# Three graph-network layers with attention, neighbour quantiles and layer normalisation

A Trainium2 kernel in Tile, and a series of changes to it. Each change is traced through the code, then its result is given.

For each batch `b`, five lanes (`front`, `pairs`, `graph`, `gather`, `sort`) record their operations in `Order` instead of emitting them; each record holds an engine, a modelled cost, the earlier operations whose regions it overlaps, and the tiles it names. `issue` then plays the records through a model of the five engines with `clock`, `coming`, `ready` and `held`, giving the tiles of each tag their slots in turn. Every operation is stored with its modelled start `t`, emitted in the order of `sorted(order)`, and pinned behind the previous operation of its engine. The framework derives all waits from that emitted order, so a write has to be emitted before the reads that need it. PE fills PSUM banks, ACT and DVE empty them into SBUF, and a final count over `M3` sets `flag`, which selects a dense fallback.

## The inputs

The reference program's inputs, by name, type and shape:

~~~text
x: float32 [32, 512, 64]
adj: float32 [32, 512, 512]
nodemask: bool [32, 512]
L1_gnn_weight: float32 [4, 1, 64, 64]
L1_gnn_bias: float32 [1, 1, 64]
L2_gnn_att_W: float32 [128, 1]
L2_gnn_att_b: float32 [1]
L3_gnn_W1: float32 [64, 128]
L3_gnn_b1: float32 [128]
L3_gnn_W2: float32 [128, 64]
L3_gnn_b2: float32 [64]
~~~

## The kernel

This version passes the check below. Parts that the changes do not touch are left out, as marked.

~~~python
from contextlib import ExitStack
import itertools
import concourse.bass as bass
import concourse.tile as tile
from concourse import mybir
from concourse._compat import with_exitstack
F32 = mybir.dt.float32
F16 = mybir.dt.float16
BF16 = mybir.dt.bfloat16
I32 = mybir.dt.int32
I16 = mybir.dt.int16
U8 = mybir.dt.uint8
AF = mybir.ActivationFunctionType
OP = mybir.AluOpType
AX = mybir.AxisListType
PSUM = bass.MemoryType.PSUM
DRAM = bass.MemoryType.DRAM
P = 128
EPS = 1e-5
TINY = 1e-15
BIG = 512.0
PAD = 16384.0
K = 24
UP = [512] * 5 + [492, 456, 400, 328, 248, 168, 60, 60, 28, 28, 16, 16] + [8] * 7 + [0]
LO = [512, 506, 498, 484, 460, 410, 346, 270, 190, 124, 66, 4, 2] + [0] * 12
HW = [256] * 8 + [164, 124, 84] + [30] * 5 + [8] * 8
GROUPS = [range(0, 2), range(2, 4), range(4, 6), range(6, 8), range(8, 11), range(11, 24)]
OFF = [0]
for _h in HW:
    OFF.append(OFF[-1] + _h)
TOT = OFF[-1]
TAUS = [(0.25, 0.25), (0.5, 0.5), (0.75, 0.25)]
def needed():
    mmax = [max([1] + [s + 1 for s in range(K) if p < UP[s]]) for p in range(512)]
    mmin = [max([1] + [s + 1 for s in range(K) if p < LO[s]]) for p in range(512)]
    rk = {m: {x for q in (1, 2, 3) for x in (q * (m - 1) // 4, -(-q * (m - 1) // 4))} for m in range(1, K + 1)}
    out = []
    for r in range(K):
        cols = [c for c in range(256)
                if any(r in rk[m] for p in (2 * c, 2 * c + 1) for m in range(mmin[p], mmax[p] + 1))]
        out.append((min(cols), max(cols) + 1) if cols else (0, 0))
    return out
# ... lines 43 to 58 left out
def hull(a, b):
    return b if a[0] >= a[1] else a if b[0] >= b[1] else (min(a[0], b[0]), max(a[1], b[1]))
def network():
    live, out = needed(), []
    for lay in reversed(layers()):
        ol = []
        for a, b, w in lay:
            na, nb = ((x[0], min(x[1], w)) for x in (live[a], live[b]))
            na, nb = (x if x[0] < x[1] else (0, 0) for x in (na, nb))
            if na == nb == (0, 0):
                continue
# ... lines 70 to 77 left out
def group(items, over=60):
    items = sorted(items)
    left, res = list(range(len(items))), []
    while left:
        cand = None
        for x, y in itertools.combinations(left, 2):
# ... lines 84 to 86 left out
            run, cur = [x], items[x][0]
            while True:
                cur = tuple(c + v for c, v in zip(cur, d))
                f = [z for z in left if items[z][0] == cur]
# ... lines 91 to 108 left out
def plan(flip):
    base = [2 * TOT, TOT] if flip else [0, TOT]
    plane, out = [0] * K, []
    for lay in network():
        mx, mn, cp, flip = [], [], [], []
        for a, b, w, na, nb, back in lay:
            x, y = base[plane[a]] + OFF[a], base[plane[b]] + OFF[b]
            if nb[1] > nb[0]:
                z = base[1 - plane[b]] + OFF[b]
                mx.append(((x, y, z), nb[0], nb[1], w))
                if back:
                    cp.append(((y, z), nb[0], nb[1], w))
                else:
                    flip.append(b)
            if na[1] > na[0]:
# ... lines 124 to 128 left out
class Order:
    ENGINES = ("PE", "DVE", "ACT", "POOL", "SP")
    HOP = 0.1
    def __init__(self, nc, tc):
        self.nc, self.tc = nc, tc
        self.on = False
        self.lane, self.batch = "", 0
        self.ops, self.tiles, self.tags, self.seen, self.masks, self.groups = [], {}, {}, {}, {}, {}
    def tile(self, pool, shape, dtype, name, bufs=1, tag=None):
        tag = f"{self.lane}_{tag or name}"
        if not self.on:
            return pool.tile(shape, dtype, tag=tag, name=name)
        t = pool.tile(shape, dtype, tag=tag, name=f"{self.lane}_{name}", bufs=bufs)
        turn = self.tags.setdefault(tag, [0, bufs])
        self.tiles[t.tensor.name] = [tag, turn[0], 0]
        turn[0] += 1
        return t
    def region(self, a):
        pitch = a.ap[0][0]
        p, o = divmod(a.offset, pitch)
        key = (o, tuple(a.ap[1:]))
        m = self.masks.get(key)
        if m is None:
            dims = [d for d in a.ap[1:] if d[0]]
            m = 1
            for step, n in sorted(dims):
                if m.bit_length() == step and m + 1 == 1 << step:
                    m = (1 << step * n) - 1
                else:
                    one, m = m, 0
                    for i in range(n):
                        m |= one << (step * i)
            m <<= o
            self.masks[key] = m
        return a.tensor.name, p, p + a.ap[0][1], m
    def op(self, engine, issue, tail, fn, outs, ins, table=None):
        if not self.on:
            fn()
            return
        i = len(self.ops)
        deps, names = {}, set()
        for a, write in [(a, False) for a in ins] + [(a, True) for a in outs]:
            if a is None or not isinstance(a, bass.AP) or a.space == DRAM:
                continue
            name, p0, p1, m = self.region(a)
            if name in self.tiles:
                names.add(name)
            elif name not in self.seen and not write:
                continue
            w, r = self.seen.setdefault(name, ([], []))
            for e in w:
                if e[2] & m and e[0] < p1 and p0 < e[1]:
                    deps[e[3]] = True
            if write:
                for e in r:
                    if e[2] & m and e[0] < p1 and p0 < e[1]:
                        deps.setdefault(e[3], False)
                for k in (w, r):
                    for e in k:
                        if p0 <= e[0] and e[1] <= p1:
                            e[2] &= ~m
                    k[:] = [e for e in k if e[2]]
                w.append([p0, p1, m, i])
            else:
                r.append([p0, p1, m, i])
        if engine == "PE":
            name, p0, p1, _ = self.region(outs[0])
            g = self.groups.setdefault(name, [])
            for e in g:
                if e[0] < p1 and p0 < e[1]:
                    deps.setdefault(e[2], False)
            g[:] = [e for e in g if not (p0 <= e[0] and e[1] <= p1)] + [(p0, p1, i)]
        deps.pop(i, None)
        for n in names:
            self.tiles[n][2] += 1
        self.ops.append((engine, issue, tail, fn, deps, names, (self.lane, self.batch), table))
    def due(self, period, stage):
        end, depth, longest = [0.0] * len(self.ops), [0.0] * len(self.ops), {}
        for i, (e, issue, tail, _, deps, _, where, _) in enumerate(self.ops):
            t = 0.0
            for d, full in deps.items():
                if self.ops[d][6] == where:
                    t = max(t, self.after(d, i, end[d], full))
            depth[i] = t
            end[i] = t + issue
            longest[where] = max(longest.get(where, 0.0), t + issue)
        key = []
        for i, o in enumerate(self.ops):
            (lane, b), (lo, hi) = o[6], stage[o[6][0]]
            key.append(period * (b + lo + (hi - lo) * depth[i] / longest[o[6]]))
        return key
    def after(self, d, i, end, full):
        a, b = self.ops[d], self.ops[i]
        if a[0] == b[0]:
            return end + (a[2] if full and a[0] != "PE" else 0.0)
        return end + a[2] + self.HOP
    def issue(self, period, stage):
        import heapq
        ops, n = self.ops, len(self.ops)
        key = self.due(period, stage)
        succ, need = [[] for _ in ops], [0] * n
        for i, o in enumerate(ops):
            need[i] = len(o[4])
            for d, full in o[4].items():
                succ[d].append((i, full))
        free = {tag: [0.0] * turn[1] for tag, turn in self.tags.items()}
# ... lines 235 to 237 left out
        given, last = set(), {}
        clock = {e: 0.0 for e in self.ENGINES}
        coming, ready = {e: [] for e in self.ENGINES}, {e: [] for e in self.ENGINES}
        at = [0.0] * n
        table = None
        for i in range(n):
            if not need[i]:
                heapq.heappush(coming[ops[i][0]], (0.0, i))
        order = []
        while len(order) < n:
            best = None
            for e in self.ENGINES:
                t = clock[e] if ready[e] else max(clock[e], coming[e][0][0]) if coming[e] else None
                if t is not None and (best is None or t < best[0]):
                    best = (t, e)
            assert best, "nothing can go on"
            t, e = best
            clock[e] = t
            while coming[e] and coming[e][0][0] <= t:
                i = heapq.heappop(coming[e])[1]
                heapq.heappush(ready[e], (key[i], i))
            i = heapq.heappop(ready[e])[1]
            engine, issue, tail, fn, deps, names, where, tab = ops[i]
            wait = None
            for name in names - given:
                tag, k, _ = self.tiles[name]
                if turn[tag] != k or not free[tag] or free[tag][0] > t:
                    wait = (tag, free[tag][0] if turn[tag] == k and free[tag] else None)
                    break
            if wait:
                if wait[1] is not None:
                    heapq.heappush(coming[e], (wait[1], i))
                else:
                    held[wait[0]].append(i)
                continue
            for name in names - given:
                tag = self.tiles[name][0]
                heapq.heappop(free[tag])
                turn[tag] += 1
                given.add(name)
                for j in held[tag]:
                    heapq.heappush(coming[ops[j][0]], (max(t, at[j]), j))
                held[tag] = []
            switch = tab is not None and tab != table
            if switch:
                table = tab
            end = t + issue + (1.28 if switch else 0.0)
            clock[e] = end
            order.append((t, len(order), i, table if switch else None))
            for name in names:
                left[name] -= 1
                last[name] = max(last.get(name, 0.0), end + tail + self.HOP)
                if not left[name]:
                    tag = self.tiles[name][0]
                    heapq.heappush(free[tag], last[name])
                    for j in held[tag]:
                        heapq.heappush(coming[ops[j][0]], (max(t, at[j]), j))
                    held[tag] = []
            for j, full in succ[i]:
                at[j] = max(at[j], self.after(i, j, end, full))
                need[j] -= 1
                if not need[j]:
                    heapq.heappush(coming[ops[j][0]], (at[j], j))
        self.on = False
        before = {}
        for _, _, i, tab in sorted(order):
            e, fn = ops[i][0], ops[i][3]
            if tab == "exp":
                before[e] = self.pin(self.nc.scalar.preload_act_table_set("natural_log_exp_and_others"), before.get(e))
            before[e] = self.pin(fn(), before.get(e))
        self.span = max(clock.values()), order
    def pin(self, ins, before):
        if before is not None:
            self.tc.add_manual_dep(ins.ins, before.name,
                                   mybir.DependencyInfo(mybir.DependencyClass.NoSync, mybir.DependencyReason.DATA),
                                   reason="order")
        return ins.ins
@with_exitstack
def tile_adj_resnorm(ctx: ExitStack, tc: tile.TileContext, x, adj, nodemask, w1k, b1k, att_w, att_b,
                     w1, b1, w2, b2, out):
    nc = tc.nc
    B, N, D = x.shape
    T = N // P
    KO = w1k.shape[0]
    HID = w1.shape[1]
    CG = 4
    QC = D // 4
    ROWS = 64
    NF = D + 4
    OB = [0, 512, 896, 1152, 1280]
    H2 = N // 2
    const = ctx.enter_context(tc.tile_pool(name="const", bufs=1))
    dram = ctx.enter_context(tc.tile_pool(name="dram", bufs=1, space=DRAM))
    pools = {}
    seq = Order(nc, tc)
    def width(a):
        n = 1
        for d in a.ap[1:]:
            n *= d[1]
        return n
    def vec(f, out, ins, one=False, scalars=(), reads=None, **kw):
        n = width(reads if reads is not None else out)
        tiles = [out] + list(ins)
        rate = 1.04e-3
        if not any(a.space == PSUM for a in tiles):
            half = all(a.dtype in (F16, BF16) for a in tiles)
            if one:
                rate = 0.26e-3 if half else 0.52e-3
            elif half:
                rate = 0.52e-3
        sc = [a for a in scalars if isinstance(a, bass.AP)]
        seq.op("DVE", 0.07 + n * rate + 0.065 * len(sc), 0.085, f, [out], list(ins) + sc)
    def tt(out, a, b, op):
        vec(lambda: nc.vector.tensor_tensor(out, a, b, op=op), out, [a, b])
    def ts(out, a, s1, s2, op0, op1=None):
        kw = {} if op1 is None else {"op1": op1}
        vec(lambda: nc.vector.tensor_scalar(out, a, s1, s2, op0=op0, **kw), out, [a], True, (s1, s2))
    def stt(out, a, s, b, op0, op1):
        vec(lambda: nc.vector.scalar_tensor_tensor(out, a, s, b, op0=op0, op1=op1), out, [a, b], False, (s,))
    def cp(out, a):
        vec(lambda: nc.vector.tensor_copy(out, a), out, [a], True)
    def recip(out, a):
        vec(lambda: nc.vector.reciprocal(out, a), out, [a])
    def reduce(out, a, op):
        vec(lambda: nc.vector.tensor_reduce(out, a, axis=AX.X, op=op), out, [a], reads=a)
    def act(out, a, f, bias=None, scale=1.0, accum_out=None):
        kw = {k: v for k, v in (("bias", bias), ("accum_out", accum_out)) if v is not None}
        n = width(out)
        table = "exp" if f in (AF.Ln, AF.Exp) else "sig" if f in (AF.Sigmoid, AF.Tanh) else None
        seq.op("ACT", 0.12 + n * 0.83e-3 + (0.09 if isinstance(bias, bass.AP) else 0.0) + (0.2 if accum_out is not None else 0.0),
             0.08, lambda: nc.scalar.activation(out, a, f, scale=scale, **kw), [out, accum_out], [a, bias], table)
    def mm(out, w, a, start, stop):
        n = width(a)
        if a.dtype == F32:
            t = max(0.115, n * 0.95e-3)
        else:
            t = max(0.03, n * (0.25e-3 if out.ap[0][1] == D else 0.45e-3))
        seq.op("PE", t, 0.2, lambda: nc.tensor.matmul(out, w, a, start=start, stop=stop), [out], [w, a])
    def tr(out, a, ident):
        seq.op("PE", 0.13 if a.dtype == F32 else 0.06, 0.2, lambda: nc.tensor.transpose(out, a, ident), [out], [a, ident])
    def dma(out, a):
        seq.op("SP", 0.06, 4.0, lambda: nc.sync.dma_start(out, a), [out], [a])
    BANKS = {"front": 2, "pairs": 2, "graph": 1, "gather": 1, "sort": 2}
    def bank(dtype=F32):
        return seq.tile(pools["ps"], [P, 512 if dtype == F32 else 1024], dtype, "bank", bufs=BANKS.get(seq.lane, 2))
    diff = const.tile([P, P], I32, name="diff")
    nc.gpsimd.iota(diff, pattern=[[1, P]], base=0, channel_multiplier=-1)
    identf = const.tile([P, P], F32, name="identf")
    ts(identf, diff, 0.0, None, op0=OP.is_equal)
    identb = const.tile([P, P], F16, name="identb")
    nc.vector.tensor_copy(identb, identf)
    UC = const.tile([P, N], F16, name="UC")
    nc.gpsimd.memset(UC, 2.0)
    ts(UC[:, :P], diff, 0.0, 2.0, op0=OP.is_gt, op1=OP.mult)
    tt(UC[:, :P], UC[:, :P], identb, op=OP.add)
    onesP = const.tile([P, P], F16, name="onesP")
    nc.gpsimd.memset(onesP, 1.0)
    ii = const.tile([P, N], I32, name="ii")
    nc.gpsimd.iota(ii, pattern=[[1, 2], [2, H2]], base=0, channel_multiplier=0)
    iotap = const.tile([P, N], F16, name="iotap")
    nc.vector.tensor_copy(iotap, ii)
    ic = const.tile([P, T], I32, name="ic")
    nc.gpsimd.iota(ic, pattern=[[1, 2], [2 * P, 2]], base=0, channel_multiplier=2)
    posc = const.tile([P, T], F32, name="posc")
    nc.vector.tensor_copy(posc, ic)
    nc.gpsimd.iota(ic, pattern=[[-P, T]], base=N - 1, channel_multiplier=-1)
    iotr = const.tile([P, T], F32, name="iotr")
    nc.vector.tensor_copy(iotr, ic)
    nc.gpsimd.iota(ic[:, 0:1], pattern=[[0, 1]], base=0, channel_multiplier=1)
    part = const.tile([P, 1], F32, name="part")
    nc.vector.tensor_copy(part, ic[:, 0:1])
    ks = const.tile([P, K], I32, name="ks")
    nc.gpsimd.iota(ks, pattern=[[1, K]], base=0, channel_multiplier=0)
    kf = const.tile([P, K], F32, name="kf")
    nc.vector.tensor_copy(kf, ks)
    tb = const.tile([P, K], F32, name="tb")
    ts(tb, kf, part, PAD, op0=OP.is_ge, op1=OP.mult)
    pads = const.tile([P, K, D], F16, name="pads")
    nc.vector.tensor_copy(pads, tb.unsqueeze(2).to_broadcast([P, K, D]))
    acc = const.tile([P, K], F32, name="acc")
    nc.vector.memset(acc, 0.0)
    tn = const.tile([P, K], F32, name="tn")
    tau = const.tile([P, 1], F32, name="tau")
# ... lines 421 to 429 left out
    tabw = const.tile([P, K, D], F16, name="tabw")
    nc.vector.tensor_copy(tabw, acc.unsqueeze(2).to_broadcast([P, K, D]))
    wk = const.tile([P, KO * D // P, D], F32, name="wk")
    nc.sync.dma_start(wk, w1k.rearrange("k u c o -> (k u c) o").rearrange("(g p) o -> p g o", p=P))
    def rows(src, n, name):
        t = const.tile([P, n], F32, name=name)
        nc.sync.dma_start(t, bass.AP(tensor=src.tensor, offset=src.offset, ap=[[0, P], [1, n]]))
        return t
    bias1 = rows(b1k, D, "bias1")
# ... lines 439 to 441 left out
    w1s = const.tile([D, HID], F32, name="w1s")
    nc.sync.dma_start(w1s, w1)
    b1s = const.tile([HID, 1], F32, name="b1s")
    nc.sync.dma_start(b1s, b1.rearrange("(h u) -> h u", u=1))
    w2s = const.tile([HID, D], F32, name="w2s")
    nc.sync.dma_start(w2s, w2)
    nm8 = const.tile([B, N], U8, name="nm8")
    nc.sync.dma_start(nm8, nodemask)
    nmf = const.tile([B, N], F32, name="nmf")
    nc.vector.tensor_copy(nmf, nm8)
    nmask = const.tile([P, T, B], F32, name="nmask")
    with tc.tile_pool(name="ps_0", bufs=1, space=PSUM) as ps:
        pm = ps.tile([P, 512], F32, name="pm")
        for t in range(T):
            nc.tensor.transpose(pm[:, t * B:(t + 1) * B], nmf[:, t * P:(t + 1) * P], identf[:B, :B])
        nc.vector.tensor_copy(nmask, pm[:, :T * B].rearrange("p (t b) -> p t b", b=B))
    xs = dram.tile([B, N, D], F32, name="xs")
    M3 = const.tile([P, B, T], F32, name="M3")
    def diag(a):
        a = a.rearrange("p t n -> p (t n)")
        return bass.AP(tensor=a.tensor, offset=a.offset, ap=[list(a.ap[0]), [N + P, T], [1, P]])
    def bc(a, n=D):
        return a.unsqueeze(2).to_broadcast([P, T, n])
    def col(name):
        return seq.tile(pools["small"], [P, T], F32, name, 2)
    def wide(name):
        return seq.tile(pools["small"], [P, T, D], F32, name)
    def bn_stats(out, a):
        vec(lambda: nc.vector.bn_stats(out, a), out, [a], reads=a)
    def bn_aggr(out, a):
        vec(lambda: nc.vector.bn_aggr(out, a), out, [a])
    def newton(y, v, n=1):
        w = col("w")
        for _ in range(n):
            tt(w, v, y, op=OP.mult)
            stt(w, w, -0.5, y, op0=OP.mult, op1=OP.mult)
            stt(y, w, 1.5, y, op0=OP.add, op1=OP.mult)
        return y
    def rsqrt(v, name):
        y = col(name)
        act(y, v, AF.Ln)
        act(y, y, AF.Exp, scale=-0.5)
        return newton(y, v)
    def rsqrt_bits(v, name):
        y = col(name)
        ts(y.bitcast(I32), v.bitcast(I32), -0.5, float(0x5F3759DF), op0=OP.mult, op1=OP.add)
        return newton(y, v, 3)
    def layernorm(dst, z):
        st = seq.tile(pools["small"], [P, T, nc.vector.BN_STATS_DIM], F32, "st", 2)
        mv = seq.tile(pools["small"], [P, T, nc.vector.BN_AGGR_DIM], F32, "mv", 2)
        for t in range(T):
            bn_stats(st[:, t, :], z[:, t, :])
        for t in range(T):
            bn_aggr(mv[:, t, :], st[:, t, :])
        var = col("var")
        ts(var, mv[:, :, 1], EPS, None, op0=OP.add)
        rs = rsqrt(var, "rs")
        for t in range(T):
            ts(dst[:, t, :], z[:, t, :], mv[:, t, 0:1], rs[:, t:t + 1], op0=OP.subtract, op1=OP.mult)
    def rowsum(a, b, name):
        pr = wide("pr")
        tt(pr, a, b, op=OP.mult)
        s = seq.tile(pools["small"], [P, T], F32, name, 2)
        reduce(s, pr, OP.add)
        return s
    def split(x3):
        x3h = seq.tile(pools["keep"], [P, 3, T, D], BF16, "x3h", 2)
        rem = wide("rem")
        cp(x3h[:, 0], x3)
        tt(rem, x3, x3h[:, 0], op=OP.subtract)
        cp(x3h[:, 1], rem)
        tt(rem, rem, x3h[:, 1], op=OP.subtract)
        cp(x3h[:, 2], rem)
        return x3h
    def load(b):
        A = seq.tile(pools["loads"], [P, T, N], F32, "A", 1)
        dma(A, adj[b].rearrange("(t p) j -> p t j", p=P))
        xa = XA[:, b % 2]
        dma(xa[:, :, :D], x[b].rearrange("(t p) d -> p t d", p=P))
        return A, xa
    def transposed(A):
        AT = seq.tile(pools["at"], [P, T, N], F32, "AT", 2)
        for j in range(T):
            pt = bank()
            for t in range(T):
                tr(pt[:, t * P:(t + 1) * P], A[:, t, j * P:(j + 1) * P], identf)
            act(AT[:, j, :], pt, AF.Copy)
        return AT
    def graph(nm, AT, m3, res):
        gm = pools["gm"]
        nbT = seq.tile(gm, [P, T, N], F16, "nbT", 1)
        ts(nbT, AT, 0.0, None, op0=OP.is_gt)
        tt(diag(nbT), diag(nbT), identb.unsqueeze(1).to_broadcast([P, T, P]), op=OP.is_gt)
        m = bank()[:, :T]
        for t in range(T):
            for k in range(T):
                mm(m[:, t:t + 1], nbT[:, k, t * P:(t + 1) * P], onesP[:, 0:1], start=(k == 0), stop=(k == T - 1))
        mi = seq.tile(pools["small"], [P, T], I32, "mi", 2)
# ... lines 540 to 549 left out
        v = seq.tile(gm, [P, T, N], F16, "v", 1)
        for t in range(T):
            pt = bank()
            for k in range(T):
                mm(pt[:, k * P:], nbT[:, k, t * P:(t + 1) * P], UC[:, :N - k * P], start=(k == 0), stop=(k == T - 1))
            act(v[:, t, :], pt, AF.Abs, bias=c[:, t:t + 1])
            ts(v[:, t, :], v[:, t, :], skip[:, t:t + 1], -1.0, op0=OP.is_equal, op1=OP.mult)
        V = seq.tile(gm, [P, T, N], F16, "V", 1)
# ... lines 558 to 569 left out
    def order(b, res):
        gm = pools["gm"]
        V = res["V"]
# ... lines 573 to 580 left out
        for t in range(T):
            junk = seq.tile(gm, [P, N], F16, "junk", 1)
# ... lines 583 to 585 left out
        perm = seq.tile(gm, [P, T, N], F16, "perm", 1, "nbT")
# ... lines 587 to 591 left out
        rr = seq.tile(pools["keep"], [P, N], F16, "rr", 3)
        act(rr, pt, AF.Copy)
        VP = seq.tile(gm, [P, T, N], F16, "VP", 1, "v")
# ... lines 595 to 599 left out
        slot = seq.tile(pools["keep"], [P, T, N], F16, "slot", 2)
# ... lines 601 to 608 left out
        ohm = seq.tile(pools["keep"], [P, N], F16, "ohm", 3)
        ts(ohm, pt, part, None, op0=OP.is_equal)
        res["slots"] = slot, ohm, rr
    def stage_graph(b, res):
        graph(nmask[:, :, b], res["AT"], M3[:, b, :], res)
        order(b, res)
    def front(b, res):
        A, xa = load(b)
        mid = pools["mid"]
        AT = transposed(A)
        res["AT"] = AT
        def amul(rhs, n):
            pt = bank()[:, :T * n].rearrange("p (t n) -> p t n", n=n)
            for t in range(T):
                for j in range(T):
                    mm(pt[:, t, :], AT[:, j, t * P:(t + 1) * P], rhs[:, j, :],
                                     start=(j == 0), stop=(j == T - 1))
            return pt
# ... lines 627 to 635 left out
        R = seq.tile(mid, [P, T, KO * D], F32, "R", 1)
# ... lines 637 to 660 left out
        RT = seq.tile(mid, [P, KO * D // P, N], F32, "RT", 1)
# ... lines 662 to 675 left out
        FL = FLS[:, b % 2]
        layernorm(FL[:, :, :D], z)
        res["FL"] = FL
    def pairs(b, res):
        mid = pools["mid"]
        AT, FL = res["AT"], res["FL"]
# ... lines 682 to 736 left out
        FT = seq.tile(mid, [NF, 3, N], F32, "FT", 1)
# ... lines 738 to 742 left out
        ob = seq.tile(mid, [P, N], F32, "ob", 1)
# ... lines 744 to 747 left out
        NS = OB[T]
        EX = seq.tile(mid, [P, 2, NS], F32, "EX", 1, "EX")
        E, X = EX[:, 0, :], EX[:, 1, :]
        R = seq.tile(mid, [P, NS], F32, "RE", 1)
        W = seq.tile(mid, [P, NS], F32, "W", 1)
# ... lines 753 to 773 left out
        Q = seq.tile(mid, [P, T, N], F32, "Q", 1)
# ... lines 775 to 784 left out
        L = seq.tile(mid, [P, T, N], F32, "L", 1, "EX")
# ... lines 786 to 804 left out
        S = wide("S")
# ... lines 806 to 846 left out
        x3 = seq.tile(pools["keep"], [P, T, D], F32, "x3", 3)
# ... lines 848 to 851 left out
    def gather(b, res):
        x3, x3h = res["x3"]
        slot, ohm, rr = res["slots"]
        for g in GROUPS:
            o0, w = OFF[g[0]], OFF[g[-1] + 1] - OFF[g[0]]
            oh = seq.tile(pools["oh"], [P, T, 2, 512], F16, "oh", 2)
# ... lines 858 to 881 left out
    def sort(b, res):
        steps, home = plans[b % 2]
        def at(o, d, n, lo, hi):
            return bass.AP(tensor=S.tensor, offset=S.offset + o + lo, ap=[list(S.ap[0]), [d, n], [1, hi - lo]])
        for mx, mn, mv in steps:
            for (x, y, z), (dx, dy, dz), n, lo, hi in mx:
                tt(at(z, dz, n, lo, hi), at(x, dx, n, lo, hi), at(y, dy, n, lo, hi), op=OP.max)
            for (x, y), (dx, dy), n, lo, hi in mn:
                tt(at(x, dx, n, lo, hi), at(x, dx, n, lo, hi), at(y, dy, n, lo, hi), op=OP.min)
            for (y, z), (dy, dz), n, lo, hi in mv:
                cp(at(y, dy, n, lo, hi), at(z, dz, n, lo, hi))
        slot, ohm, rr = res["slots"]
        x3, x3h = res["x3"]
        agg = seq.tile(pools["fin"], [P, H2], F32, "agg", 1)
        rs = sorted((r for r in range(K) if need[r][1] > need[r][0]), key=lambda r: need[r] != (0, H2))
        first = rs[0]
        assert need[first] == (0, H2)
        while rs:
# ... lines 900 to 905 left out
            for r, o in put:
                lo, hi = need[r]
                for h in range(2):
                    mm(pt[h * D:(h + 1) * D, o:o + hi - lo], tabw[:, r, :], ohm[:, h * H2 + lo:h * H2 + hi],
                       start=True, stop=True)
            pr = seq.tile(pools["fin"], [P, 512], F32, "prod", 1)
            for r, o in put:
# ... lines 913 to 922 left out
        ap = seq.tile(pools["fin"], [P, 2, P], F32, "ap", 1)
        act(ap, pt[:, :2 * P].rearrange("p (u c) -> p u c", u=2), AF.Copy)
        PT = seq.tile(pools["fin"], [P, T, N], F32, "PT", 1)
        for u in range(T):
            ts(PT[:, u, :], rr, posc[:, u:u + 1], None, op0=OP.is_equal)
        po = bank()
        for h in range(2):
            for u in range(2):
                mm(po[:D, :], ap[:, u, h * D:(h + 1) * D], PT[:, 2 * h + u, :], start=(h == 0 and u == 0), stop=False)
        for t in range(T):
            mm(po[:D, t * P:(t + 1) * P], x3[:, t, :], identf, start=False, stop=(t == T - 1))
        dense(po, None, x3, out[b:b + 1], nmask[:, :, b])
    def dense(po, x3T, x3, dst, nm):
        fin = pools["fin"]
        oT = seq.tile(fin, [D, N], F32, "oT", 1)
        if x3T is None:
            act(oT, po[:D, :], AF.Copy)
        else:
            tt(oT, po[:D, :], x3T, op=OP.add)
        ph = bank()
        mm(ph[:HID, :], w1s, oT, start=True, stop=True)
        hT = seq.tile(fin, [HID, N], F32, "hT", 1)
        act(hT, ph[:HID, :], AF.Relu, bias=b1s)
        py = bank()[:, :T * D].rearrange("p (t n) -> p t n", n=D)
        for t in range(T):
            mm(py[:, t, :], hT[:, t * P:(t + 1) * P], w2s, start=True, stop=True)
        z = wide("zo")
        tt(z, py, bias2.unsqueeze(1).to_broadcast([P, T, D]), op=OP.add)
# ... lines 951 to 955 left out
    STAGES = {"front": (0, 1), "pairs": (1, 2), "graph": (1, 2), "gather": (2, 3), "sort": (3, 4)}
    nc.scalar.preload_act_table_set("natural_log_exp_and_others")
    with ExitStack() as fast:
        def pool(name, bufs, **kw):
            pools[name] = fast.enter_context(tc.tile_pool(name=name, bufs=bufs, **kw))
        pool("loads", 2)
        pool("at", 2)
        pool("mid", 1)
        pool("gm", 1)
# ... lines 965 to 968 left out
        pool("fin", 1)
        pool("ps", 1, space=PSUM)
        S = pools["S"].tile([P, 3 * TOT], F32, name="S")
        XA = pools["S"].tile([P, 2, T, D + 1], F32, name="XA")
        nc.gpsimd.memset(XA[:, :, :, D:], 1.0)
        FLS = pools["S"].tile([P, 2, T, NF], F32, name="FLS")
        nc.gpsimd.memset(FLS[:, :, :, D + 1:D + 2], 1.0)
        FR = pools["S"].tile([P, 2, T, NF], F32, name="FR")
        nc.gpsimd.memset(FR[:, 0, :, D:D + 1], 1.0)
        nc.gpsimd.memset(FR[:, 0, :, D + 2:D + 3], 0.0)
        nc.gpsimd.memset(FR[:, 1, :, D + 3:], 0.0)
        seq.on = True
        for b in range(B):
            res = {}
            seq.batch = b
            for lane, f in (("front", front), ("pairs", pairs), ("graph", stage_graph), ("gather", gather), ("sort", sort)):
                seq.lane = lane
                f(b, res)
        seq.issue(110.0, STAGES)
        seq.lane = "dense"
    with tc.tile_pool(name="chk", bufs=1) as chk, tc.tile_pool(name="ps_1", bufs=2, space=PSUM) as ps:
        pools["ps"] = ps
        ge = chk.tile([P, K + 1, B * T], F16, name="ge")
        for s in range(K + 1):
            ts(ge[:, s, :], M3.rearrange("p b t -> p (b t)"), float(s), None, op0=OP.is_gt)
        cnt = chk.tile([1, K + 1, B], F32, name="cnt")
        bad = chk.tile([1, 1], F32, name="bad")
        nc.vector.memset(bad, 0.0)
        b1_ = chk.tile([1, B], F32, name="b1_")
        b2_ = chk.tile([1, 1], F32, name="b2_")
        for s in range(K + 1):
            pt = bank()
            mm(pt[:1, :B * T], onesP[:, 0:1], ge[:, s, :], start=True, stop=True)
            nc.vector.tensor_reduce(cnt[:, s, :], pt[:1, :B * T].rearrange("p (b t) -> p b t", t=T), axis=AX.X, op=OP.add)
            for lim, op in ((UP[s] if s < K else 0, OP.is_gt), (LO[s] if s < K else 0, OP.is_lt)):
                ts(b1_, cnt[:, s, :], float(lim), None, op0=op)
                nc.vector.tensor_reduce(b2_, b1_, axis=AX.X, op=OP.max)
                tt(bad, bad, b2_, op=OP.max)
        flag = const.tile([1, 1], I32, name="flag")
        nc.vector.tensor_copy(flag, bad)
    def dense_layer3(iv):
        core, mid, keep = pools["core"], pools["gm"], pools["keep"]
        one = bass.ds(iv, 1)
        A = core.tile([P, T, N], F32, name="A", bufs=1)
        nc.sync.dma_start(A, adj[one].rearrange("o (t p) j -> p (o t) j", p=P))
        x3 = keep.tile([P, T, D], F32, name="x3")
        nc.sync.dma_start(x3, xs[one].rearrange("o (t p) d -> p (o t) d", p=P))
        m8 = keep.tile([P, T], U8, name="m8")
        nc.sync.dma_start(m8, nodemask[one].rearrange("o (t p) -> p (o t)", p=P))
        nm = keep.tile([P, T], F32, name="nm")
        nc.vector.tensor_copy(nm, m8)
        AT = transposed(A)
        m3 = keep.tile([P, T], F32, name="m3")
        res = {}
        graph(nm, AT, m3, res)
        V = res["V"]
        VT = keep.tile([P, T, N], F16, name="VT")
        for j in range(T):
            pt = bank(F16)
            for t in range(T):
                nc.tensor.transpose(pt[:, t * P:(t + 1) * P], V[:, t, j * P:(j + 1) * P], identb)
            nc.vector.tensor_copy(VT[:, j, :], pt[:, :N])
        x3T = keep.tile([D, N], F32, name="x3T")
        pt = bank()
        for t in range(T):
            nc.tensor.transpose(pt[:D, t * P:(t + 1) * P], x3[:, t, :], identf)
        act(x3T, pt[:D, :], AF.Copy)
        xd = dram.tile([D, N], F32, name="xd")
# ... lines 1037 to 1041 left out
        Q = keep.tile([P, N], F16, name="Q")
        ts(Q, pt, -0.25, None, op0=OP.add)
        wa = keep.tile([P, N], F16, name="wa")
        wb = keep.tile([P, N], F16, name="wb")
# ... lines 1046 to 1050 left out
        XB, SS, VV, TT = {}, {}, {}, {}
        comb = {}
        acc = {}
        def fetch(g):
            XB[g] = core.tile([P, CG, N], F32, name="XB")
            nc.sync.dma_start(XB[g], bass.AP(tensor=xd.tensor, offset=xd.offset + g * CG * N,
                                             ap=[[0, P], [N, CG], [1, N]]))
        def put(h):
            for t in range(T):
                for q in range(3):
                    a = parts[h][:, t, q:q + (QC - 1) * (ROWS + 3) + 1:ROWS + 3]
                    nc.gpsimd.tensor_copy(a, x3h[:, q, t, h * QC:(h + 1) * QC])
        def order(c):
            xr = XB[c // CG][:, c % CG, :]
            S = core.tile([P, T, N], F16, name="S", bufs=3)
            fix = core.tile([P, T, P], F16, name="fix")
            for j in range(T):
                xc = x3[:, j, c:c + 1]
                ts(S[:, j, j * P:], xr[:, j * P:], xc, -0.5, op0=OP.is_ge, op1=OP.add)
                if j:
                    ts(S[:, j, :j * P], xr[:, :j * P], xc, -0.5, op0=OP.is_gt, op1=OP.add)
                stt(fix[:, j, :], xr[:, j * P:(j + 1) * P], xc, tie, op0=OP.is_equal, op1=OP.mult)
            tt(diag(S), diag(S), fix, op=OP.add)
            SS[c] = S
        def count(c):
            S = SS.pop(c)
            v = core.tile([P, T, N], F16, name="v", bufs=3)
            for k2 in range(T // 2):
                pc = pools["ps_c"].tile([P, 2, N], F32, name="pc")
                for k in range(2):
                    kk = 2 * k2 + k
                    for j in range(T):
                        nc.tensor.matmul(pc[:, k, :], S[:, j, kk * P:(kk + 1) * P], VT[:, j, :],
                                         start=(j == 0), stop=(j == T - 1))
                nc.scalar.activation(v[:, 2 * k2:2 * k2 + 2, :], pc, AF.Abs, bias=nbig)
            VV[c] = v
        def tents(c):
            v = VV.pop(c)
            e = core.tile([P, T, N], F16, name="e", bufs=3)
            tt(e, v, Q.unsqueeze(1).to_broadcast([P, T, N]), op=OP.subtract)
            ts(v, v, -1.0, 0.0, op0=OP.add, op1=OP.min)
            ei = e.bitcast(I16)
            ts(ei, ei, 0x7FFF, None, op0=OP.bitwise_and)
            ts(e, e, -1.0, 0.0, op0=OP.add, op1=OP.min)
            TT[c] = v, e
        def gather(c):
            h, cc = divmod(c, QC)
            h2, s = divmod(h, 2)
            if cc == 0:
                put(h)
                if s == 0:
                    acc[h2] = [pools["ps_a"].tile([P, N], F32, name=f"acc{i}") for i in range(2)]
            for i, w in enumerate(TT.pop(c)):
                for k in range(T):
                    nc.tensor.matmul(acc[h2][i][s * ROWS:(s + 1) * ROWS, :],
                                     parts[h][:, k, cc * ROWS:(cc + 1) * ROWS], w[:, k, :],
                                     start=(cc == 0 and k == 0), stop=(cc == QC - 1 and k == T - 1))
            if s == 1 and cc == QC - 1:
                cm = core.tile([P, N], F32, name=f"comb{h2}", bufs=1)
                c2 = core.tile([P, N], F32, name="comb2", bufs=1)
# ... lines 1111 to 1114 left out
        for n in range(-1, D + 2):
            if n == -1:
                fetch(0)
            if 0 <= n + 1 < D:
                if (n + 1) % CG == 0 and n + 1 + CG < D:
                    fetch((n + 1) // CG + 1)
                order(n + 1)
            if 0 <= n < D:
                count(n)
            if 0 <= n - 1 < D:
                tents(n - 1)
            if 0 <= n - 2 < D:
                gather(n - 2)
        po = bank()
        for h in range(2):
# ... lines 1130 to 1132 left out
    with tc.If(flagv > 0):
        with ExitStack() as slow:
            def pool(name, bufs, **kw):
                pools[name] = slow.enter_context(tc.tile_pool(name="d" + name, bufs=bufs, **kw))
            pools.clear()
            pool("at", 1)
            pool("gm", 1)
            pool("small", 2)
            pool("keep", 1)
            pool("core", 2)
            pool("fin", 1)
            pool("ps", 4, space=PSUM)
            pool("ps_c", 1, space=PSUM)
            pool("ps_a", 1, space=PSUM)
            cst = slow.enter_context(tc.tile_pool(name="dconst", bufs=1))
            tie = cst.tile([P, P], F32, name="tie")
            ts(tie, diff, 0.0, -1.0, op0=OP.is_lt, op1=OP.mult)
            stt(tie, identf, BIG - 0.5, tie, op0=OP.mult, op1=OP.add)
            quarter = cst.tile([P, P], F16, name="quarter")
            nc.gpsimd.memset(quarter, 0.25)
            nbig = cst.tile([P, 1], F32, name="nbig")
            nc.gpsimd.memset(nbig, -BIG)
            parts = []
            for h in range(4):
                t = cst.tile([P, T, QC * ROWS], BF16, name=f"parts{h}")
# ... lines 1158 to 1160 left out
            rowi = cst.tile([P, D], I32, name="rowi")
            for h in range(2):
                f = cst.tile([P, D], F32, name=f"fold{h}")
                g = cst.tile([P, D], F32, name="foldg")
# ... lines 1165 to 1178 left out
_INS = ["x", "adj", "nodemask", "L1_gnn_weight", "L1_gnn_bias", "L2_gnn_att_W", "L2_gnn_att_b",
        "L3_gnn_W1", "L3_gnn_b1", "L3_gnn_W2", "L3_gnn_b2"]
def build(inputs):
# ... lines 1182 to 1185 left out
    for name in _INS:
# ... lines 1187 to 1190 left out
        args.append(nc.dram_tensor(f"in_{name}_dram", a.shape, mybir.dt.from_np(a.dtype), kind="ExternalInput").ap())
    args.append(nc.dram_tensor("out_0_dram", inputs["x"].shape, F32, kind="ExternalOutput").ap())
# ... lines 1193 to 1195 left out
def kernel(**inputs):
    from concourse.bass_utils import run_bass_kernel_spmd
    nc, arrays = build(inputs)
    r = run_bass_kernel_spmd(nc, [arrays], core_ids=[0])
    return r.results[0]["out_0_dram"]
~~~

## The check

Each version is built for the chip and then run in the instruction-level simulator with its race detector on. The run must end, and the outputs must be finite and agree with the reference within bounds. A version can fail by a data race (a PSUM bank conflict among them), a semaphore race, a deadlock, NaN or inf, wrong values, a read of memory that it has not written, or a refusal by the build. The simulator fills memory that was never written with NaN and refuses most reads of bytes that still belong to an earlier tile. Tile gives a tile its slot at its first write; tiles of one tag take their slots in the order in which the code first writes them, while other ready work may be reordered; a deadlock over slots is found when the kernel is built.

## Change 1, to the kernel above

This one passes the check and is taken as given; a later change starts from it.

~~~diff
--- before.py
+++ after.py
@@ -222,7 +222,7 @@
         if a[0] == b[0]:
             return end + (a[2] if full and a[0] != "PE" else 0.0)
         return end + a[2] + self.HOP
-    def issue(self, period, stage):
+    def issue(self, period, stage, filler, fill):
         import heapq
         ops, n = self.ops, len(self.ops)
         key = self.due(period, stage)
@@ -299,9 +299,13 @@
                 if not need[j]:
                     heapq.heappush(coming[ops[j][0]], (at[j], j))
         self.on = False
-        before = {}
-        for _, _, i, tab in sorted(order):
+        before, spare = {}, 0.0
+        for t, _, i, tab in sorted(order):
             e, fn = ops[i][0], ops[i][3]
+            if e == "PE":
+                for _ in range(int((t - spare) * fill / 0.22)):
+                    before[e] = self.pin(filler(), before.get(e))
+                spare = t + ops[i][1]
             if tab == "exp":
                 before[e] = self.pin(self.nc.scalar.preload_act_table_set("natural_log_exp_and_others"), before.get(e))
             before[e] = self.pin(fn(), before.get(e))
@@ -365,19 +369,19 @@
         n = width(out)
         table = "exp" if f in (AF.Ln, AF.Exp) else "sig" if f in (AF.Sigmoid, AF.Tanh) else None
         seq.op("ACT", 0.12 + n * 0.83e-3 + (0.09 if isinstance(bias, bass.AP) else 0.0) + (0.2 if accum_out is not None else 0.0),
-             0.08, lambda: nc.scalar.activation(out, a, f, scale=scale, **kw), [out, accum_out], [a, bias], table)
+             0.3, lambda: nc.scalar.activation(out, a, f, scale=scale, **kw), [out, accum_out], [a, bias], table)
     def mm(out, w, a, start, stop):
-        n = width(a)
+        n, m = width(a), width(w)
         if a.dtype == F32:
-            t = max(0.115, n * 0.95e-3)
+            t = max(0.9e-3 * m, 0.86e-3 * n)
         else:
-            t = max(0.03, n * (0.25e-3 if out.ap[0][1] == D else 0.45e-3))
-        seq.op("PE", t, 0.2, lambda: nc.tensor.matmul(out, w, a, start=start, stop=stop), [out], [w, a])
+            t = max(0.055, n * (0.25e-3 if m == D else 0.43e-3))
+        seq.op("PE", t, 0.6, lambda: nc.tensor.matmul(out, w, a, start=start, stop=stop), [out], [w, a])
     def tr(out, a, ident):
-        seq.op("PE", 0.13 if a.dtype == F32 else 0.06, 0.2, lambda: nc.tensor.transpose(out, a, ident), [out], [a, ident])
+        seq.op("PE", 0.13 if a.dtype == F32 else 0.06, 0.6, lambda: nc.tensor.transpose(out, a, ident), [out], [a, ident])
     def dma(out, a):
         seq.op("SP", 0.06, 4.0, lambda: nc.sync.dma_start(out, a), [out], [a])
-    BANKS = {"front": 2, "pairs": 2, "graph": 1, "gather": 1, "sort": 2}
+    BANKS = {"front": 1, "pairs": 2, "graph": 1, "gather": 1, "sort": 2}
     def bank(dtype=F32):
         return seq.tile(pools["ps"], [P, 512 if dtype == F32 else 1024], dtype, "bank", bufs=BANKS.get(seq.lane, 2))
     diff = const.tile([P, P], I32, name="diff")
@@ -984,7 +988,8 @@
             for lane, f in (("front", front), ("pairs", pairs), ("graph", stage_graph), ("gather", gather), ("sort", sort)):
                 seq.lane = lane
                 f(b, res)
-        seq.issue(110.0, STAGES)
+        idle = pools["ps"].tile([P, N], F32, tag="idle", name="idle", bufs=1)
+        seq.issue(110.0, STAGES, lambda: nc.tensor.matmul(idle, identb, UC, start=True, stop=True), 0.8)
         seq.lane = "dense"
     with tc.tile_pool(name="chk", bufs=1) as chk, tc.tile_pool(name="ps_1", bufs=2, space=PSUM) as ps:
         pools["ps"] = ps
~~~

## Change 2, to the kernel above

~~~diff
--- before.py
+++ after.py
@@ -276,7 +276,7 @@
                 turn[tag] += 1
                 given.add(name)
                 for j in held[tag]:
-                    heapq.heappush(coming[ops[j][0]], (max(t, at[j]), j))
+                    heapq.heappush(coming[ops[j][0]], (t, j))
                 held[tag] = []
             switch = tab is not None and tab != table
             if switch:
@@ -291,7 +291,7 @@
                     tag = self.tiles[name][0]
                     heapq.heappush(free[tag], last[name])
                     for j in held[tag]:
-                        heapq.heappush(coming[ops[j][0]], (max(t, at[j]), j))
+                        heapq.heappush(coming[ops[j][0]], (t, j))
                     held[tag] = []
             for j, full in succ[i]:
                 at[j] = max(at[j], self.after(i, j, end, full))
~~~

The change requeues operations waiting in `held` at the current time `t`, instead of `max(t, at[j])`, both when a tile is given its slot and when one is freed. Two things are to be checked: whether `t` at each requeue is never below `at[j]` for the held operations, and whether `sorted(order)` still places every operation after those it depends on.

An operation enters `held` only after a pop from `ready[e]` at some `t`. It reached `ready[e]` from a `coming` entry not above that `t`, first pushed as `(at[j], j)` once `need[j]` was zero. `at[j]` changes only while `need[j]` counts down, so it is fixed and not above the `t` of the hold.

After that, `t` never falls. Each step takes the smallest time over the engines, and `clock[e] = t` stores it. New entries lie at `t` or above: successors at `after(...)`, which is at least `end`; blocked operations at `free[tag][0] > t`; requeued ones at `t`. At either requeue `t` is therefore at least `at[j]`, and `max(t, at[j])` had the value `t`.

Entries `(t, len(order), i, ...)` are appended with non-falling `t`, so sorting returns the order of issue. An operation is queued only once all its producers have been appended, so each stays behind them. The operation that receives a slot needs `free[tag][0]` not above `t`, which includes the last user's `end + tail + self.HOP`; slot reuse also stays in order.

Verdict: it passes the check.

Result: the version passed the check.

## Change 3, on top of change 1

~~~diff
--- before.py
+++ after.py
@@ -252,7 +252,6 @@
                     best = (t, e)
             assert best, "nothing can go on"
             t, e = best
-            clock[e] = t
             while coming[e] and coming[e][0][0] <= t:
                 i = heapq.heappop(coming[e])[1]
                 heapq.heappush(ready[e], (key[i], i))
~~~

The change deletes `clock[e] = t`, so the clock of the chosen engine advances only when an operation is actually issued. Two things are to be checked: whether an operation left in `ready[e]` after a blocked pop and `continue` is still issued at a `t` no earlier than its `at`, and whether `sorted(order)` keeps each tile's first write after the last use of its slot's previous tile.

With `ready[e]` empty, `t` is `coming[e][0][0]`, above the clock of an idle engine, and the inner `while` moves every operation due at that time. Two consumers on engine `e` whose latest producer is the same operation on another engine tie, since `after` gives both `end + a[2] + self.HOP`. If the first popped lacks a slot, `continue` leaves `clock[e]` at the end of the engine's previous operation. The second is popped at that old clock; only its tiles are tested, never `at[i]`. Blocked pops are routine: a freed slot wakes `held` at `t`, but after a 512-column ACT copy it is free 0.545 + 0.3 + 0.1 = 0.945 later.

The operation that receives a slot still needs `free[tag][0]` not above `t`. Later operations on that tile find it in `given`, skip the test, and with a rewound `t` can sort ahead of it.

Where the old clock lies before the producer's own `t`, `sorted(order)` emits the consumer before its producer, and no wait protects a read traced before its write. The graph lane has one slot each for `bank`, `nbT`, `v`, `V` and `junk`; wrong values read there can run down its chain into `slot`, which `gather` receives.

Verdict: it produces NaN or inf.

Result: the version produced NaN or inf.

~~~text
NonfiniteError: graph_slot_6394 has 1573 nonfinite elements, 0.6000518798828125%
~~~

## Change 4, to the kernel above

~~~diff
--- before.py
+++ after.py
@@ -252,7 +252,6 @@
                     best = (t, e)
             assert best, "nothing can go on"
             t, e = best
-            clock[e] = t
             while coming[e] and coming[e][0][0] <= t:
                 i = heapq.heappop(coming[e])[1]
                 heapq.heappush(ready[e], (key[i], i))
@@ -291,7 +290,7 @@
                     tag = self.tiles[name][0]
                     heapq.heappush(free[tag], last[name])
                     for j in held[tag]:
-                        heapq.heappush(coming[ops[j][0]], (max(t, at[j]), j))
+                        heapq.heappush(coming[ops[j][0]], (t, j))
                     held[tag] = []
             for j, full in succ[i]:
                 at[j] = max(at[j], self.after(i, j, end, full))
~~~

The change deletes `clock[e] = t` from the selection step and requeues operations held for a freed slot at `t` instead of `max(t, at[j])`. Two things are to be checked: whether the `t` at which a freed tile requeues `held` operations is at least their `at[j]`, and whether operations remaining in `ready[e]` after a `continue` get times that keep producers before consumers in `sorted(order)`.

The freeing requeue is safe as long as `t` never falls, because a held operation has `at[j]` no higher than the `t` of its pop when time runs forward. The deleted `clock[e] = t` provided that. Without it, an idle engine jumps to `coming[e][0][0]`, a blocked pop reaches `continue`, and, if `ready[e]` still holds an operation, the next selection uses the old `clock[e]`. A tile freed at such a rewound `t` requeues operations at `(t, j)`, which can lie below their `at[j]`. This second fault needs a rewound `t`, so the deleted line acts first.

Operations left in `ready[e]` are hit directly. Two consumers whose latest producer is the same operation on another engine have the same `at`, `end + a[2] + self.HOP`, and move to `ready[e]` together. The first finds no slot; the second is issued at the clock where the engine fell idle, which can lie before its producer's own `t`. No line compares that time with `at[i]`.

In that case `sorted(order)` emits the consumer first, and waits follow the emitted order, so it can read memory not yet written. In the graph lane, where `bank`, `nbT`, `v`, `V` and `junk` have one slot each, wrong values can be carried into `slot`, the tile handed to `gather`.

Verdict: it produces NaN or inf.

Result: the version produced NaN or inf.

~~~text
NonfiniteError: graph_slot_544 has 3050 nonfinite elements, 1.163482666015625%
~~~
